# A change to a kernel

A Trainium2 kernel in raw Bass. Each change is traced through the code before it is run; then its result is given, and at the end why.

## The inputs

From the reference program:

~~~python
kernel_name = 'mk_vit_tower_cls_d1_tok_img1024_r4_d450f7'
~~~

The reference program's inputs, by name, type and shape:

~~~text
x: float32 [128, 3, 224, 224]
cls_tok: float32 [1, 1, 256]
L0_tok_W: float32 [256, 768]
L0_tok_b: float32 [256]
L0_attn_W_DQ: float32 [128, 16]
L0_attn_W_UQ: float32 [16, 128]
L0_attn_W_DKV: float32 [256, 16]
L0_attn_W_UKV: float32 [32, 256]
L0_attn_W_QR: float32 [64, 16]
L0_attn_W_KR: float32 [64, 16]
L0_attn_W_O: float32 [16, 16]
L0_attn_q_norm_w: float32 [16]
L0_attn_k_norm_w: float32 [16]
L0_ffn_cn_w1: float32 [256, 256]
L0_ffn_cn_b1: float32 [256]
L0_ffn_cn_w2: float32 [256, 128]
L0_ffn_cn_b2: float32 [128]
L0_ffn_cn_w3: float32 [128, 64]
L0_ffn_cn_b3: float32 [64]
L0_ffn_cn_w4: float32 [64, 1]
L0_ffn_cn_b4: float32 [1]
L0_ffn_gc_w1: float32 [256, 128]
L0_ffn_gc_b1: float32 [128]
L0_ffn_gc_w2: float32 [128, 64]
L0_ffn_gc_b2: float32 [64]
L0_ffn_gc_w3: float32 [64, 1]
L0_ffn_gc_b3: float32 [1]
L0_ffn_adaptive_range: float32 [1]
~~~

## The kernel

This version passes the check below. Parts that the changes do not touch are left out, as marked.

~~~python
from contextlib import ExitStack
import concourse.bass as bass
from concourse import mybir
F32 = mybir.dt.float32
BF16 = mybir.dt.bfloat16
F32R = mybir.dt.float32r
ALU = mybir.AluOpType
ACT = mybir.ActivationFunctionType
AX = mybir.AxisListType
P = 128
D = 256
FT = D // P
H = 16
HD = D // H
SLOT = 32
HG = H // 4
LN_EPS = 1e-5
RMS_EPS = 1.1920929e-07
NEG = -1e30
CYCLES = 3
LN_EXP_SET = 6
Q, K, V, R = range(4)
def build(nc, a, out):
    B, _, KT, NP = a["x"].shape
    T = NP + 1
    TS = [P, T - P]
    T1 = TS[1]
    TE = T + T % 2
    E1 = TE - P
    DL = a["wdq"].shape[0]
    NR = a["wqr"].shape[0]
# ... lines 32 to 34 left out
    h1_dram = nc.dram_tensor("h1_scratch", (B, T, D), F32, kind="Internal").ap()
    mx_dram = nc.dram_tensor("mx_scratch", (2, H, T), F32, kind="Internal").ap()
    ctx = ExitStack()
    with ctx:
        def sb(name, shape, dt=F32):
            return ctx.enter_context(nc.sbuf_tensor(name, shape, dt))
        def sem(name):
            return ctx.enter_context(nc.semaphore(name))
        ps = ctx.enter_context(nc.psum_tensor("ps", [P, 8, 512], F32))
        w_tok = sb("w_tok", [P, KT, D])
        tok_add = sb("tok_add", [P, 2, D])
        w_qkv = sb("w_qkv", [P, 4, 8, HD])
        wk_row = sb("wk_row", [P, HD])
        wq_row = sb("wq_row", [P, HD])
        ident = sb("ident", [P, P])
        ident_b = sb("ident_b", [P, P], BF16)
        ident_r = sb("ident_r", [P, P], F32R)
# ... lines 52 to 82 left out
        c_tf = sb("c_tf", [P, 1])
        c_gf = sb("c_gf", [P, 1])
        c_base = sb("c_base", [P, 1])
        xb = sb("xb", [P, 2, KT, T])
        h = sb("h", [P, 4, 2, D])
        h1 = sb("h1", [P, 2, 2, D])
        st = sb("st", [P, 2, 6])
# ... lines 90 to 109 left out
        with ExitStack() as first:
            def sb0(name, shape, dt=F32):
                return first.enter_context(nc.sbuf_tensor(name, shape, dt))
# ... lines 113 to 125 left out
        X = sb("X", [P, 2, 3, FT, N2])
# ... lines 127 to 138 left out
        SETS = ((0, 1, 2), (3, 4, 5))
        SBANK = (6, 7, 0, 1, 2, 3, 0, 1, 2, 3, 0, 1)
        W = (6, 7)
        KB, QB = (3, 4, 0, 5), (1, 2, 3, 4)
        HB = (4, 5)
        PB = ((4, 6), (7, 5))
        MB, CB = 0, (1, 2)
        s_w = sem("weights_loaded")
        s_blk = sem("qkv_blocks_loaded")
        s_cp = sem("pool_constants")
        s_cv = sem("dve_constants")
        s_k2 = sem("k2_spare_cleared")
        s_pw = sem("weight_products_ready")
        s_pwc = sem("weight_products_copied")
        x_loaded = [sem("x_loaded0"), sem("x_loaded1")]
        h1_stored = [sem("h1_stored0"), sem("h1_stored1")]
        tok_done = sem("tok_done")
        h_ready = sem("h_ready")
        bn_done = sem("bn_done")
        mv_ready = sem("mv_ready")
# ... lines 159 to 162 left out
        hnT_ready = sem("hnT_ready")
        qkv_done = sem("qkv_done")
        qkv_ready = sem("qkv_ready")
# ... lines 166 to 203 left out
        def two(name):
            return [sem(f"{name}_c{c}") for c in range(2)]
# ... lines 206 to 214 left out
        PAIRS = B // 4
        def pairs(eng, body):
            for i in range(PAIRS):
                body(i, i > 0, i < PAIRS - 1)
        def state(cyc):
            return 2 - cyc % 2 if cyc else 0
        block = ctx.enter_context(nc.Block())
        small_w = [
            (w_tok[:], a["w_tok"]),
            (tok_add[:, 0, :], a["tok_b"].partition_broadcast(P)),
            (tok_add[:, 1, :], a["tok_b"].partition_broadcast(P)),
            (wk_row[:], a["wk"].partition_broadcast(P)),
            (wq_row[:], a["wq"].partition_broadcast(P)),
            (wdq[:], a["wdq"]), (wuqT[:], a["wuqT"]), (wdkv[:], a["wdkv"]), (wukvT[:], a["wukvT"]),
            (wqr[:], a["wqr"]), (wkr[:], a["wkr"]), (woT[:], a["woT"]),
# ... lines 230 to 239 left out
            (gc_b2[:], a["gc_b2"].rearrange("(p o) -> p o", o=1)),
            (gc_b3[:, 0:1], a["gc_b3"].partition_broadcast(P)),
            (ar[:], a["ar"].partition_broadcast(P)),
        ]
        N_CV = 20
        N_W = 16 * (len(small_w) + 1)
        def images(eng, step):
            for n in range(-1, B + 3):
                step(n, n % 4)
        def there(m):
            return not isinstance(m, int) or 0 <= m < B
        def later(m, n):
            return not isinstance(m, int) or m >= n
        @block.sync
        def _(sp):
            for dst, src in small_w:
                sp.dma_start(dst, src).then_inc(s_w, 16)
            sp.wait_ge(s_w, N_W - 16)
            sp.dma_start(tok_add[0:1, 0, :], a["cls"]).then_inc(s_w, 16)
            def load_x(m, par):
                sp.dma_start(xb[:, par, :, 1:T], a["x"][m]).then_inc(x_loaded[par], 16)
            def store_h1(m, par):
                sp.wait_ge(h1_ready, m * 2 + 1)
                sp.dma_start(h1_dram[m, 0:P, :], h1[:, par, 0, :]).then_inc(h1_stored[par], 16)
                sp.wait_ge(h1_ready, m * 2 + 2)
                sp.dma_start(h1_dram[m, P:T, :], h1[0:T1, par, 1, :]).then_inc(h1_stored[par], 16)
            load_x(0, 0)
            load_x(1, 1)
            sp.wait_ge(s_cv, 1)
            sp.wait_ge(s_pwc, 5)
            for n in range(8):
                sp.dma_start(w_qkv[HD * n:HD * n + HD, :, n, :], small[:, :, :]).then_inc(s_blk, 16)
            sp.wait_ge(s_cv, N_CV)
            def pad(dst, src, pairs_, s):
                for c in range(2):
                    rows = slice(c * P // 2, c * P // 2 + P // 2)
                    sp.dma_start(dst[rows, c, pairs_, :].bitcast(F32), src[rows, pairs_, :].bitcast(F32)).then_inc(s, 16)
            def max_rows(m):
                sp.wait_ge(mxT_ready, m + 1)
                sp.dma_start(mx_dram[m % 2], mxT[:].bitcast(F32)).then_inc(mx_stored, 16)
                sp.wait_ge(mx_stored, m * 16 + 16)
                sp.wait_ge(qZ_loaded, m * 32 + 32)
                for c in range(2):
                    row = c * P // 2 + 3 * HD
                    sp.dma_start(qZ[row:row + 1, c, :, 0:T].bitcast(F32),
                                 mx_dram[m % 2:m % 2 + 1, c:H:2, :]).then_inc(mx_loaded, 16)
            def step(n, r):
                par = 1 - r % 2
                if there(n - 2):
                    max_rows(n - 2)
                if there(n - 3):
                    store_h1(n - 3, par)
                if there(n - 1):
                    for half in range(2):
                        sp.wait_ge(kT_ready, n * 4 + 2 * half - 2)
                        pad(kZ, kT[:, par], slice(4 * half, 4 * half + 4), kZ_loaded[half])
                    if there(n - 2):
                        sp.wait_ge(t_done, n * 12 - 12)
                    else:
                        sp.wait_ge(qT_ready, n * 4)
                    pad(qZ, qT, slice(0, H // 2), qZ_loaded)
                if there(n + 3):
                    sp.wait_ge(tok_done, n * 2 + 4)
                    load_x(n + 3, par)
            images(sp, step)
            for par in range(2):
                sp.wait_ge(h1_stored[par], 16 * B + 1)
            def load2(dst, i, c, s):
                for t in range(2):
                    src = h1_dram[:, t * P:t * P + TS[t], :].rearrange("(g n) p d -> g p n d", n=2)
                    sp.dma_start(dst[0:TS[t], c, t, :, :], src[i * 2 + c]).then_inc(s[c], 16)
# ... lines 311 to 313 left out
            def store_out(i, c):
                for t in range(2):
                    sp.wait_ge(y_ready[c], i * 2 + t + 1)
                    dst = out[:, t * P:t * P + TS[t], :].rearrange("(g n) p d -> g p n d", n=2)
                    sp.dma_start(dst[i * 2 + c], hk[0:TS[t], c, t, :, :]).then_inc(out_stored[c], 16)
            def next_hl(i):
                for c in range(2):
                    sp.wait_ge(hn2_ready[c], i * 4)
                    load2(hl, i, c, hl_loaded)
            def store_and_next_hk(i):
                for c in range(2):
                    store_out(i, c)
                    sp.wait_ge(out_stored[c], i * 32 + 32)
                    load2(hk, i + 1, c, hk_loaded)
# ... lines 328 to 338 left out
        def _(pool):
            g = nc.gpsimd
            g.memset(ident[:], 0.0).then_inc(s_cp, 1)
            g.memset(mask0[:], 0.0).then_inc(s_cp, 1)
            g.memset(mask1[:], 0.0).then_inc(s_cp, 1)
# ... lines 344 to 346 left out
            for par in range(2):
                g.memset(ve[:, par, :], 0.0).then_inc(h1_stored[par], 1)
            pool.wait_ge(s_cp, 6)
            g.affine_select(out=ident[:], in_=ident[:], compare_op=ALU.not_equal, fill=1.0, base=0,
# ... lines 351 to 357 left out
            def wait(semaphore, value):
                pool.wait_ge(semaphore, value).then_inc(pool_waits, 1)
            def norm(m, t):
                M = TS[t]
                n = m * 2 + t + 1
                wait(mv_ready, n)
                g.tensor_scalar(ve[:M, t, :], mv[:M, t, 1:2], LN_EPS, None, ALU.add).then_inc(ve_done, 1)
                pool.wait_ge(ve_done, n)
                g.tensor_tensor(rstd[:M, t, :], ve[:M, t, :], power[:M, 0:1], ALU.pow).then_inc(rstd_done, 1)
            def select(m, i):
                wait(e_done, m * 12 + 3 * i + 2)
                v = p0[:, i, :, 0:P]
                g.affine_select(out=v, in_=v, compare_op=ALU.is_ge, fill=0.0, base=0,
                                pattern=[[0, HG], [1, P]], channel_multiplier=-1).then_inc(m_done, 1)
                wait(e_done, m * 12 + 3 * i + 3)
                v = p1[:T1, i, :, :]
                g.affine_select(out=v, in_=v, compare_op=ALU.is_ge, fill=0.0, base=0,
                                pattern=[[0, HG], [1, T1]], channel_multiplier=-1).then_inc(m_done, 1)
            def k_weighted(m, r, t):
                M = TS[t]
                n = m * 2 + t + 1
                k = qkv[:M, r, t, K, :, 0:HD]
                wk = wk_row[:M, :].rearrange("p (o d) -> p o d", o=1).to_broadcast([M, H, HD])
                wait(qk_normed, n)
                g.tensor_tensor(k, k, wk, ALU.mult).then_inc(kw_done, 1)
                pool.wait_ge(kw_done, n)
                g.tensor_tensor(k, k, qkv[:M, r, t, R, :, 0:HD], ALU.add).then_inc(k_ready, 1)
            def k_low_part(m, r, t):
                M = TS[t]
                wait(k_high, m * 2 + t + 1)
                g.tensor_tensor(k2[:M, t, :, 2, :], qkv[:M, r, t, K, :, 0:HD], k2[:M, t, :, 0, :].bitcast(F32),
                                ALU.subtract).then_inc(k2_ready, 1)
            def q_low_part(m, r, t):
                M = TS[t]
                wait(q_high, m * 2 + t + 1)
                g.tensor_tensor(q2[:M, t, :, 1, :], qkv[:M, r, t, Q, :, 0:HD], q2[:M, t, :, 0, :].bitcast(F32),
                                ALU.subtract).then_inc(q2_ready, 1)
            def residual(m, r):
                for t in range(2):
                    M = TS[t]
                    pool.wait_ge(att_ready, m * 2 + t + 1)
                    if later(m, 2):
                        pool.wait_ge(h1_stored[r % 2], m * 16 - 16 * (r % 2) + 1)
                    g.tensor_tensor(h1[:M, r % 2, t, :], h[:M, r, t, :], att[:M, t, :], ALU.add)\
                     .then_inc(h1_ready, 1)
            def step(n, r):
                if there(n - 3):
                    residual(n - 3, (r + 1) % 4)
                if there(n):
                    k_weighted(n, r, 0)
                if there(n + 1):
                    norm(n + 1, 0)
                if there(n - 2):
                    select(n - 2, 0)
                    select(n - 2, 1)
                if there(n + 1):
                    norm(n + 1, 1)
                if there(n - 2):
                    select(n - 2, 2)
                    select(n - 2, 3)
                if there(n):
                    k_weighted(n, r, 1)
                    k_low_part(n, r, 0)
                    q_low_part(n, r, 0)
                    q_low_part(n, r, 1)
                    k_low_part(n, r, 1)
            pool.wait_ge(s_cv, N_CV)
            pool.wait_ge(s_w, N_W)
            images(pool, step)
            def norm2(i, c):
                wait(mv2_ready[c], i * 4 + 4)
                g.tensor_scalar(ve2[:, c, :], mv2[:, c, :, 1], LN_EPS, None, ALU.add).then_inc(ve2_done[c], 1)
                pool.wait_ge(ve2_done[c], i + 1)
                g.tensor_tensor(rstd2[:, c, :], ve2[:, c, :], power[:, 0:4], ALU.pow).then_inc(rstd2_done[c], 1)
# ... lines 432 to 435 left out
        def _(act):
            s = nc.scalar
            def copy(o, i_):
                return s.activation(o, i_, ACT.Copy)
            def exps(m, i):
                b0, b1, b2 = SETS[i % 2]
                for jj in range(2):
                    act.wait_ge(t_done, m * 12 + 3 * i + jj + 1)
                    s.activation(p0[:, i, 2 * jj:2 * jj + 2, :],
                                 ps[:, (b0, b1)[jj], 0:2 * TE].rearrange("p (a b) -> p a b", b=TE)[:, :, 0:T],
                                 ACT.Exp).then_inc(e_done, 1)
                act.wait_ge(t_done, m * 12 + 3 * i + 3)
                s.activation(p1[:T1, i, :, :], ps[:T1, b2, 0:4 * E1].rearrange("p (a b) -> p a b", b=E1)[:, :, 0:T1],
                             ACT.Exp).then_inc(e_done, 1)
            def hnT_copy(m, t):
                act.wait_ge(hnT_done, m * 2 + t + 1)
                a, b = t * P, t * P + TS[t]
                copy(hnT[:, :, a:b], ps[:, HB[t], 0:N2].rearrange("p (f n) -> p f n", f=FT)[:, :, a:b])\
                    .then_inc(hnT_ready, 1)
            def qkv_copy(m, r, t, g):
                M = TS[t]
                bank = ps[:M, PB[t][g], :]
                act.wait_ge(qkv_done, m * 4 + 2 * t + g + 1)
                s.activation(sq[:M, t].rearrange("p s (f g h) d -> p g (s f) (h d)", f=FT, g=2)[:, g],
                             bank[:, 0:D].rearrange("p (a e) -> p a e", a=4), ACT.Square).then_inc(sq_ready, 1)
                copy(qkv[:M, r, t, :, :, 0:HD].rearrange("p s (f g h) d -> p g (s f) h d", f=FT, g=2)[:, g],
                     bank.rearrange("p (a h d) -> p a h d", a=8, d=HD)).then_inc(qkv_ready, 1)
            def rms(m):
                act.wait_ge(ss_ready, m * 2 + 2)
                s.activation(ls[:], ss[:], ACT.Ln, bias=rms_eps[:, 0:1], scale=1.0 / HD).then_inc(ls_ready, 1)
                act.wait_ge(ls_ready, m + 1)
                s.activation(rs[:], ls[:], ACT.Exp, scale=-0.5).then_inc(rs_ready, 1)
            def q_high_part(m, r, t):
                M = TS[t]
                act.wait_ge(qk_normed, m * 2 + t + 1)
                x_ = qkv[:M, r, t, Q, :, 0:HD].rearrange("p h (o d) -> p h o d", o=1)
                copy(q2[:M, t, :, 0:3:2, :], x_.to_broadcast([M, H, 2, HD])).then_inc(q_high, 1)
            def ctx_copy(m, jj, done):
                act.wait_ge(pv_done, m * 2 + jj + 1)
                copy(ctxT[:, 2 * jj:2 * jj + 2, :], ps[:, W[jj], 0:N2].rearrange("p (a b) -> p a b", b=T))\
                    .then_inc(done, 1)
            def kT_copy(m, par, b):
                act.wait_ge(qk_transposed, m * 8 + b + 1)
                copy(kT[:, par, 2 * b:2 * b + 2, :], ps[:, KB[b], 0:2 * TE].rearrange("p (a b) -> p a b", b=TE))\
                    .then_inc(kT_ready, 1)
            def qT_copy(m, b):
                act.wait_ge(qk_transposed, m * 8 + 4 + b + 1)
                copy(qT[:, 2 * b:2 * b + 2, :], ps[:, QB[b], 0:2 * TE].rearrange("p (a b) -> p a b", b=TE))\
                    .then_inc(qT_ready, 1)
            def step(n, r):
                if there(n - 1):
                    kT_copy(n - 1, 1 - r % 2, 0)
                    kT_copy(n - 1, 1 - r % 2, 1)
                if there(n):
                    rms(n)
                if there(n - 1):
                    kT_copy(n - 1, 1 - r % 2, 2)
                    kT_copy(n - 1, 1 - r % 2, 3)
                if there(n - 1):
                    if there(n - 2):
                        act.wait_ge(qZ_loaded, n * 32 - 32)
                    qT_copy(n - 1, 0)
                    qT_copy(n - 1, 1)
                if there(n - 1):
                    qT_copy(n - 1, 2)
                    qT_copy(n - 1, 3)
                if there(n - 2):
                    for i in range(4):
                        exps(n - 2, i)
                if there(n + 1):
                    hnT_copy(n + 1, 0)
                if there(n):
                    q_high_part(n, r, 0)
                    q_high_part(n, r, 1)
                if there(n - 2):
                    ctx_copy(n - 2, 0, ctx0_ready)
                if there(n + 1):
                    hnT_copy(n + 1, 1)
                if there(n - 2):
                    ctx_copy(n - 2, 1, ctx1_ready)
                if there(n + 1):
                    for t in range(2):
                        for f in range(2):
                            qkv_copy(n + 1, (r + 1) % 4, t, f)
            s.add_instruction(mybir.InstLoadActFuncSet(name=nc.get_next_instruction_name(), ins=[], outs=[],
                                                       engine=s.engine, act_func_set_id=LN_EXP_SET))
            act.wait_ge(s_cv, N_CV)
            act.wait_ge(s_cp, 10)
            images(act, step)
            def x_copy(i, c):
                for f in range(FT):
                    act.wait_ge(x_done[c], i * 2 + f + 1)
                    copy(X[:, c, 0, f, :], ps[:, 4 * c + f, 0:N2]).then_inc(x_ready[c], 1)
            def gnet(i, c, l):
                act.wait_ge(g_done[c], i * 3 + l + 1)
                if l == 0:
                    s.activation(ga1[:, c, :], ps[:G1, 4 * c + 3, 0:2], ACT.Gelu, bias=gc_b1[:, 0:1],
                                 scale=1.0 / T).then_inc(g_ready[c], 1)
                elif l == 1:
                    s.activation(ga2[:, c, :], ps[:G2, 4 * c + 3, 0:2], ACT.Gelu, bias=gc_b2[:, 0:1])\
                     .then_inc(g_ready[c], 1)
                else:
                    s.activation(gth[:, c, :], ps[:, 4 * c + 3, 0:2], ACT.Tanh, bias=gc_b3[:, 1:2], scale=0.5)\
                     .then_inc(g_ready[c], 1)
# ... lines 540 to 595 left out
        def _(dve):
            v = nc.vector
            v.memset(w_qkv[:], 0.0).then_inc(s_cv, 1)
            v.memset(qkv[:], 0.0).then_inc(s_cv, 1)
            v.memset(xb[:, :, :, 0:1], 0.0).then_inc(s_cv, 1)
            v.memset(qZ[:].bitcast(F32), 0.0).then_inc(s_cv, 1)
            v.memset(kZ[:].bitcast(F32), 0.0).then_inc(s_cv, 1)
            v.memset(q2[:].bitcast(F32), 0.0).then_inc(s_cv, 1)
            v.memset(ss[:], 1.0).then_inc(s_cv, 1)
            v.memset(k2[:, :, :, 0:3, :].bitcast(F32), 0.0).then_inc(s_cv, 1)
            v.memset(k2[:, :, :, 3, :].bitcast(F32), 0.0).then_inc(s_k2, 1)
            dve.wait_ge(s_k2, 1)
            v.memset(k2[:, :, :, 3, 0:1].bitcast(F32), 1.0).then_inc(s_cv, 1)
            for b in W:
                v.memset(ps[:, b, :], 0.0).then_inc(s_cv, 1)
            dve.wait_ge(s_cv, 2)
            v.memset(qkv[:, :, :, V, :, HD:HD + 1].rearrange("p a t h o -> p (a t) h o"), 1.0).then_inc(s_cv, 1)
            dve.wait_ge(s_w, N_W)
            v.tensor_scalar(wq_row[:], wq_row[:], float(HD) ** -0.5, None, ALU.mult).then_inc(s_cv, 1)
            dve.wait_ge(s_cv, 13)
            v.tensor_tensor(wk_row[:], wk_row[:], wq_row[:], ALU.mult).then_inc(s_cv, 1)
            dve.wait_ge(s_cp, 10)
            v.memset(mv2[:], 1.0).then_inc(s_cv, 1)
            v.tensor_copy(ident_b[:], ident[:]).then_inc(s_cv, 1)
            v.tensor_copy(ident_r[:], ident[:]).then_inc(s_cv, 1)
            v.tensor_copy(cn_w4r[:], cn_w4[:, 0:1].to_broadcast([F3, P]))
            v.tensor_copy(gc_w3r[:], gc_w3[:, 0:1].to_broadcast([G2, P]))
            v.tensor_scalar(cn_b4[:, 1:2], cn_b4[:, 0:1], 0.5, None, ALU.mult)
            v.tensor_scalar(gc_b3[:, 1:2], gc_b3[:, 0:1], 0.5, None, ALU.mult)
            v.tensor_scalar(c_tf[:], sign[:], ar[:, 0:1], 0.3, ALU.mult, ALU.mult).then_inc(s_cv, 1)
            v.tensor_scalar(c_gf[:], sign[:], ar[:, 0:1], 0.7, ALU.mult, ALU.mult).then_inc(s_cv, 1)
            v.tensor_scalar(c_base[:], sign[:], 0.1, None, ALU.mult).then_inc(s_cv, 1)
            dve.wait_ge(s_pw, 4)
            v.tensor_copy(small[:, Q, :], ps[:HD, 0, 0:HD]).then_inc(s_pwc, 1)
# ... lines 630 to 633 left out
            v.tensor_copy(small[:, V, :], ps[:HD, 4, 0:HD]).then_inc(s_pwc, 1)
            def embed(m, par, t):
                M = TS[t]
                dve.wait_ge(tok_done, m * 2 + t + 1)
                if later(m, 4):
                    dve.wait_ge(h1_ready, m * 2 + t - 7)
                v.tensor_tensor(h[:M, par, t, :], ps[:M, W[t], 0:D], tok_add[:M, t, :], ALU.add)\
                 .then_inc(h_ready, 1)
            def stats(m, par, t):
                M = TS[t]
                n = m * 2 + t + 1
                dve.wait_ge(h_ready, n)
                v.bn_stats(st[:M, t, :], h[:M, par, t, :]).then_inc(bn_done, 1)
                dve.wait_ge(bn_done, n).then_inc(dve_waits, 1)
                v.bn_aggr(mv[:M, t, :], st[:M, t, :]).then_inc(mv_ready, 1)
            def hn_apply(m, par, t):
                M = TS[t]
                dve.wait_ge(rstd_done, m * 2 + t + 1)
                v.tensor_scalar(hn[:M, t, :], h[:M, par, t, :], mv[:M, t, 0:1], rstd[:M, t, :],
                                ALU.subtract, ALU.mult).then_inc(hn_ready, 1)
            def mxT_copy(m):
                dve.wait_ge(mx_transposed, m + 1)
                if m:
                    dve.wait_ge(mx_stored, m * 16)
                v.tensor_copy(mxT[:], ps[:H, MB, 0:T]).then_inc(mxT_ready, 1)
            def rms_sum(m, t):
                M = TS[t]
                dve.wait_ge(sq_ready, m * 4 + 2 * t + 2)
                v.tensor_reduce(ss[:M, t, :], sq[:M, t].rearrange("p s h d -> p (s h) d"), AX.X, ALU.add)\
                 .then_inc(ss_ready, 1)
            def rms_small(m):
                dve.wait_ge(ss_ready, m * 2 + 2)
                v.tensor_scalar(xh[:], ss[:], -0.5 / HD, -0.5 * RMS_EPS, ALU.mult, ALU.add).then_inc(xh_ready, 1)
                dve.wait_ge(rs_ready, m + 1)
                v.tensor_tensor(y2[:], rs[:], rs[:], ALU.mult).then_inc(y2_ready, 1)
                dve.wait_ge(xh_ready, m + 1)
                dve.wait_ge(y2_ready, m + 1)
                v.tensor_tensor(y2[:], y2[:], xh[:], ALU.mult).then_inc(y2x_ready, 1)
                dve.wait_ge(y2x_ready, m + 1)
                v.scalar_tensor_tensor(rms[:], y2[:], 1.5, rs[:], ALU.add, ALU.mult).then_inc(rms_ready, 1)
            def rms_mul(m, r_, t):
                M = TS[t]
                dve.wait_ge(rms_ready, m + 1)
                qk = qkv[:M, r_, t, Q:K + 1, :, 0:HD]
                r = rms[:M, t, :].rearrange("p (s h o) -> p s h o", s=2, o=1).to_broadcast([M, 2, H, HD])
                v.tensor_tensor(qk, qk, r, ALU.mult).then_inc(qk_normed, 1)
            def k_sum(m, r, t):
                M = TS[t]
                n = m * 2 + t + 1
                k = qkv[:M, r, t, K, :, 0:HD]
                dve.wait_ge(k_ready, n)
                if t == 0 and there(m - 1):
                    dve.wait_ge(qk_transposed, m * 8 - 4)
                k4 = k.rearrange("p h (o d) -> p h o d", o=1).to_broadcast([M, H, 2, HD])
                v.tensor_copy(k2[:M, t, :, 0:2, :], k4).then_inc(k_high, 1)
            def attend(m):
                for t in range(2):
                    M = TS[t]
                    c = ps[:M, CB[t], :].rearrange("p (h d) -> p h d", d=SLOT)
                    dve.wait_ge(ctx_transposed, m * 2 + t + 1)
                    v.reciprocal(rden[:M, t, :], c[:, :, HD]).then_inc(rden_done, 1)
                    dve.wait_ge(rden_done, m * 2 + t + 1)
                    if later(m, 1):
                        dve.wait_ge(h1_ready, m * 2 + t - 1)
                    r = rden[:M, t, :].rearrange("p (h o) -> p h o", o=1).to_broadcast([M, H, HD])
                    v.tensor_tensor(att[:M, t, :].rearrange("p (h d) -> p h d", d=HD), c[:, :, 0:HD], r,
                                    ALU.mult).then_inc(att_ready, 1)
            def maxima(m, i):
                n = m * 12 + 3 * i
                b0, b1, b2 = SBANK[3 * i:3 * i + 3]
                dve.wait_ge(s_done, n + 1)
                v.tensor_reduce(mx[:, 0, 4 * i:4 * i + 4], ps[:, b0, :].rearrange("p (a b) -> p a b", b=P),
                                AX.X, ALU.max, negate=True).then_inc(s_max, 1)
                for jj, b in enumerate((b1, b2)):
                    dve.wait_ge(s_done, n + 2 + jj)
                    v.tensor_reduce(mx[:T1, 1, 4 * i + 2 * jj:4 * i + 2 * jj + 2],
                                    ps[:T1, b, 0:2 * TE].rearrange("p (a b) -> p a b", b=TE),
                                    AX.X, ALU.max, negate=True).then_inc(s_max, 1)
            def step(n, r):
                xr = (r + 1) % 4
                if there(n):
                    rms_sum(n, 0)
                    rms_sum(n, 1)
                if there(n - 3):
                    attend(n - 3)
                if there(n):
                    rms_small(n)
                    rms_mul(n, r, 0)
                    rms_mul(n, r, 1)
                if there(n + 1):
                    embed(n + 1, xr, 0)
                    stats(n + 1, xr, 0)
                if there(n + 1):
                    hn_apply(n + 1, xr, 0)
                    embed(n + 1, xr, 1)
                    stats(n + 1, xr, 1)
                if there(n - 1):
                    maxima(n - 1, 0)
                if there(n + 1):
                    hn_apply(n + 1, xr, 1)
                if there(n - 1):
                    maxima(n - 1, 1)
                if there(n):
                    k_sum(n, r, 0)
                if there(n - 1):
                    maxima(n - 1, 2)
                if there(n):
                    k_sum(n, r, 1)
                if there(n - 1):
                    maxima(n - 1, 3)
                    mxT_copy(n - 1)
            images(dve, step)
            def stats2(i, c):
                dve.wait_ge(hl_loaded[c], i * 32 + 32)
                for k in range(4):
                    t, n = divmod(k, 2)
                    v.bn_stats(st2[:TS[t], c, k, :], hl[:TS[t], c, t, n, :]).then_inc(bn2_done[c], 1)
                dve.wait_ge(bn2_done[c], i * 4 + 4).then_inc(dve_waits, 1)
                for k in range(4):
                    M = TS[k // 2]
                    v.bn_aggr(mv2[:M, c, k, :], st2[:M, c, k, :]).then_inc(mv2_ready[c], 1)
            def apply2(i, c, first):
                dve.wait_ge(rstd2_done[c], i + 1)
                if not first:
                    dve.wait_ge(x_done[c], i * 2)
                for k in range(4):
                    t, n = divmod(k, 2)
                    M = TS[t]
                    v.tensor_scalar(hn2[:M, c, k, :], hl[:M, c, t, n, :], mv2[:M, c, k, 0:1],
                                    rstd2[:M, c, k:k + 1], ALU.subtract, ALU.mult).then_inc(hn2_ready[c], 1)
            def gsums(i, c):
                dve.wait_ge(x_ready[c], i * 2 + 2)
                v.tensor_reduce(gsum[:, c, :, :], X[:, c, 0, :, :].rearrange("p f (n t) -> p (f n) t", t=T), AX.X,
                                ALU.add).then_inc(gsum_ready[c], 1)
            def alphas(i, c):
                dve.wait_ge(g_ready[c], i * 3 + 3)
                v.tensor_scalar(alpha[:, c, :], gth[:, c, :], c_gf[:, 0:1], c_base[:, 0:1], ALU.mult, ALU.add)\
                 .then_inc(alpha_ready[c], 1)
            def update(i, c, cyc, first):
# ... lines 773 to 787 left out
                dve.wait_ge(u0_ready[c], n)
                v.tensor_tensor(new[:, 0, :], base[:, c, 0, :], u0[:, c, :], ALU.add).then_inc(x0_new[c], 1)
                v.scalar_tensor_tensor(u1[:, c, :], old[:, 0, :], c_tf[:, 0:1], th[:, c, :], ALU.mult, ALU.mult)\
                 .then_inc(u1_ready[c], 1)
# ... lines 792 to 794 left out
            def finish(i, c):
                dve.wait_ge(hk_loaded[c], i * 32 + 32)
                for t in range(2):
                    M = TS[t]
                    dve.wait_ge(y_done[c], i * 2 + t + 1)
                    y = hk[:M, c, t, :, :]
                    v.tensor_tensor(y, y, ps[:M, 4 * c + 2 + t, :].rearrange("p (n d) -> p n d", n=2), ALU.add)\
                     .then_inc(y_ready[c], 1)
# ... lines 803 to 838 left out
        def _(pe):
            t_ = nc.tensor
            pe.wait_ge(s_w, N_W)
            t_.matmul(ps[:HD, 0, 0:HD], wdq[:], wuqT[:], start=True, stop=True).then_inc(s_pw, 1)
            for c in range(2):
                mm = t_.matmul(ps[:HD, 1, 0:HD], wdkv[:, c, :], wukvT[:, c, 0:HD], start=c == 0, stop=c == 1)
# ... lines 845 to 847 left out
            mm.then_inc(s_pw, 1)
            t_.matmul(ps[:HD, 3, 0:HD], wkr[:], wqr[:], start=True, stop=True).then_inc(s_pw, 1)
            pe.wait_ge(s_pwc, 3)
            t_.matmul(ps[:HD, 4, 0:HD], a_v[:], woT[:], start=True, stop=True).then_inc(s_pw, 1)
            pe.wait_ge(s_cv, N_CV)
            pe.wait_ge(s_pwc, 5)
            pe.wait_ge(s_cp, 10)
            def tok(m, par, t, ks):
                M = TS[t]
                for k in ks:
                    mm = t_.matmul(ps[:M, W[t], 0:D], xb[:, par, k, t * P:t * P + M], w_tok[:, k, :],
                                   start=k == 0, stop=k == KT - 1)
                if KT - 1 in ks:
                    mm.then_inc(tok_done, 1)
            def mx_transpose(m):
                for t in range(2):
                    M = TS[t]
                    mm = t_.transpose(ps[:H, MB, t * P:t * P + M], mx[:M, t, :], ident[:M, :M])
                mm.then_inc(mx_transposed, 1)
            def hn_transpose(m, t):
                M = TS[t]
                pe.wait_ge(hn_ready, m * 2 + t + 1)
                for f in range(FT):
                    mm = t_.transpose(ps[:, HB[t], f * T + t * P:f * T + t * P + M],
                                      hn[:M, t, f * P:f * P + P], ident[:M, :M])
                mm.then_inc(hnT_done, 1)
            def project(m, t):
                M = TS[t]
                for f in range(FT):
                    for g in range(2):
                        rows = slice(g * P // 2, g * P // 2 + P // 2)
                        bank = ps[:M, PB[t][g], :].rearrange("p (s f e) -> p f s e", s=4, f=FT)
                        mm = t_.matmul(bank[:, f], hnT[rows, f, t * P:t * P + M],
                                       w_qkv[rows, :, 4 * g:4 * g + 4, :].rearrange("p s h d -> p s (h d)"),
                                       start=True, stop=True)
                        if f == FT - 1:
                            mm.then_inc(qkv_done, 1)
            def scoresT(m, par, i):
                n = m * 12 + 3 * i
                b0, b1, b2 = SETS[i % 2]
                def products(b, x_, j, keys, queries, last):
                    M, N = keys.stop - keys.start, queries.stop - queries.start
                    mm = t_.matmul(ps[:M, b, x_ * 2 * N:x_ * 2 * N + 2 * N].rearrange("p (a b) -> p a b", b=N),
                                   kT[:, par, j, keys], qZ[:, :, j, queries], start=x_ == 0, stop=last)
                    if last:
                        mm.then_inc(t_done, 1)
# ... lines 894 to 905 left out
            def pv(m, r, jj):
                pe.wait_ge(m_done, m * 8 + 4 * jj + 4)
                for j2 in range(2):
                    j = 2 * jj + j2
                    for i in range(4):
                        t_.matmul(ps[SLOT * i:SLOT * i + HD + 1, W[jj], j2 * T:j2 * T + T],
                                  qkv[:, r, 0, V, 4 * j + i, :], p0[:, j, i, :], start=True, stop=False,
                                  tile_position=(0, SLOT * i))
                    for i in range(4):
                        mm = t_.matmul(ps[SLOT * i:SLOT * i + HD + 1, W[jj], j2 * T + P:j2 * T + T],
                                       qkv[:T1, r, 1, V, 4 * j + i, :], p1[:T1, j, i, :], start=False, stop=True,
                                       tile_position=(0, SLOT * i))
                mm.then_inc(pv_done, 1)
            def qk_transpose(x2, banks, b):
                for j2 in range(2):
                    h = 2 * (2 * b + j2)
                    for t in range(2):
                        M = (P, E1)[t]
                        mm = t_.transpose(ps[:, banks[b], j2 * TE + t * P:j2 * TE + t * P + M].bitcast(F32R),
                                          x2[:M, t, h:h + 2, :, :].rearrange("p h s d -> p (h s d)"),
                                          ident_r[:M, :M])
                mm.then_inc(qk_transposed, 1)
            def ctx_transpose(m, t):
                M = TS[t]
                for j in range(4):
                    mm = t_.transpose(ps[:M, CB[t], j * P:j * P + P], ctxT[:, j, t * P:t * P + M], ident[:, :])
                mm.then_inc(ctx_transposed, 1)
            def scores(m, i):
                for u in range(3):
                    use = 3 * i + u
                    b = SBANK[use]
                    if use < 2 and there(m + 2):
                        pe.wait_ge(h_ready, m * 2 + 5 + use)
                    elif 2 <= use < 6 and there(m - 1):
                        pe.wait_ge(e_done, m * 12 + use - 7)
                    elif use >= 6:
                        pe.wait_ge(s_max, m * 12 + use - 3)
                    if u == 0:
                        for x_ in range(2):
# ... lines 945 to 949 left out
                    else:
                        j = 2 * i + u - 1
                        bank = ps[:T1, b, 0:2 * TE].rearrange("p (a b) -> p a b", b=TE)
                        t_.matmul(bank, qT[:, j, P:T], kZ[:, :, j, :], start=True, stop=False)
                        t_.matmul(bank[:, :, P:TE], ident_b[:T1, :T1], mask1[:T1], start=False, stop=True)\
                          .then_inc(s_done, 1)
            def step(n, r):
                m, o, x = n - 1, n - 2, n + 1
                xpar = 1 - r % 2
                def embed_part(t, part):
                    if there(x):
                        if part == 0:
                            if t == 0:
                                pe.wait_ge(x_loaded[xpar], x * 8 + 16 - 8 * xpar)
                            if there(n):
                                pe.wait_ge(qkv_ready, n * 4 + 2 + t)
                        tok(x, xpar, t, (2 * part, 2 * part + 1))
                if there(m):
                    pe.wait_ge(k2_ready, n * 2)
                    qk_transpose(k2, KB, 0)
                    if there(n):
                        pe.wait_ge(qkv_ready, n * 4 + 1)
                    qk_transpose(k2, KB, 1)
                embed_part(0, 0)
                if there(m):
# ... lines 975 to 977 left out
                    if there(n):
                        pe.wait_ge(qkv_ready, n * 4 + 4)
                    qk_transpose(k2, KB, 3)
                elif there(n):
                    pe.wait_ge(qkv_ready, n * 4 + 4)
                embed_part(0, 1)
                if there(n - 3):
# ... lines 985 to 1020 left out
                if there(o):
                    if there(m):
                        pe.wait_ge(s_max, n * 12 - 11)
                    elif there(x):
                        pe.wait_ge(h_ready, x * 2 + 1)
                    pv(o, (r + 2) % 4, 0)
                if there(x):
                    hn_transpose(x, 1)
                if there(o):
                    if there(m):
                        pe.wait_ge(s_max, n * 12 - 10)
                    elif there(x):
                        pe.wait_ge(h_ready, x * 2 + 2)
                    pv(o, (r + 2) % 4, 1)
                if there(m):
                    pe.wait_ge(kZ_loaded[1], n * 32)
                    scores(m, 2)
                if there(x):
                    if isinstance(n, int) and n == -1:
                        pe.wait_ge(s_blk, 128)
                    pe.wait_ge(hnT_ready, x * 2 + 1)
                    if there(o):
                        pe.wait_ge(ctx0_ready, n - 1)
                    project(x, 0)
# ... lines 1045 to 1060 left out
            def x_transpose(i, c):
                pe.wait_ge(hn2_ready[c], i * 4 + 4)
                for f in range(FT):
                    for k in range(4):
                        t, n = divmod(k, 2)
                        M = TS[t]
                        mm = t_.transpose(ps[:, 4 * c + f, n * T + t * P:n * T + t * P + M],
                                          hn2[:M, c, k, f * P:f * P + P], ident[:M, :M])
                    mm.then_inc(x_done[c], 1)
# ... lines 1070 to 1081 left out
            def layer(i, c, cyc, l, prev=True, nxt=True):
# ... lines 1083 to 1104 left out
                elif l == 2:
                    pe.wait_ge(l_ready[c], n + 3)
                    pe.wait_ge(g_ready[c], i * 3 + 6 if last and nxt and c else i * 3 + 4 if last and nxt else i * 3 + 3)
                    t_.matmul(ps[:F3, 4 * c + 3, 0:N2], cn_w3[:], a2[:, c, :], start=True, stop=True)\
                      .then_inc(l_done[c], 1)
# ... lines 1110 to 1113 left out
            def y_transpose(i, c, nxt):
# ... lines 1115 to 1118 left out
                for t in range(2):
                    M = TS[t]
# ... lines 1121 to 1166 left out
def kernel(**inputs):
    import numpy as np
    import concourse.bacc as bacc
    from concourse.bass_utils import run_bass_kernel_spmd
    def lay(name, prefix="L0_"):
        return np.asarray(inputs[prefix + name])
    x = np.asarray(inputs["x"])
    B, C, Hh, Ww = x.shape
    S = 16
    gh, gw = Hh // S, Ww // S
    KT = C * S * S // P
    patches = x.reshape(B, C, gh, S, gw, S).transpose(0, 1, 3, 5, 2, 4).reshape(B, KT, P, gh * gw)
    w = lay("tok_W")
    arrays = {
        "x": patches.transpose(0, 2, 1, 3),
        "cls": np.asarray(inputs["cls_tok"]).reshape(1, D),
        "w_tok": w.T.reshape(KT, P, D).transpose(1, 0, 2),
        "tok_b": lay("tok_b"),
        "wdq": lay("attn_W_DQ"), "wuqT": lay("attn_W_UQ").T,
        "wdkv": lay("attn_W_DKV").reshape(2, P, HD).transpose(1, 0, 2),
        "wukvT": lay("attn_W_UKV").T.reshape(2, P, 2 * HD).transpose(1, 0, 2),
        "wqr": lay("attn_W_QR"), "wkr": lay("attn_W_KR"), "woT": lay("attn_W_O").T,
        "wq": lay("attn_q_norm_w"), "wk": lay("attn_k_norm_w"), "ar": lay("ffn_adaptive_range"),
    }
    for n in ("cn_w1", "cn_b1", "cn_w2", "cn_b2", "cn_w3", "cn_b3", "cn_w4", "cn_b4",
# ... lines 1192 to 1196 left out
    for n, arr in arrays.items():
        arr = np.ascontiguousarray(arr)
        feeds[f"in_{n}"] = arr
        aps[n] = nc.dram_tensor(f"in_{n}", arr.shape, mybir.dt.from_np(arr.dtype), kind="ExternalInput").ap()
    shape = (B, gh * gw + 1, D)
    out = nc.dram_tensor("out", shape, F32, kind="ExternalOutput").ap()
# ... lines 1203 to 1206 left out
~~~

## The check

Each version is built for the chip and then run in the instruction-level simulator with its race detector on. The run must end, and the outputs must be finite and agree with the reference within bounds. A version can fail by a data race, a semaphore race, a deadlock, NaN or inf, wrong values, a read of memory that it has not written, or a refusal by the build. The simulator fills memory that was never written with NaN and refuses most reads of bytes that still belong to an earlier tile.

## Change 1, to the kernel above

~~~diff
--- before.py
+++ after.py
@@ -42,7 +42,8 @@
             return ctx.enter_context(nc.semaphore(name))
         ps = ctx.enter_context(nc.psum_tensor("ps", [P, 8, 512], F32))
         w_tok = sb("w_tok", [P, KT, D])
-        tok_add = sb("tok_add", [P, 2, D])
+        tok_bT = sb("tok_bT", [P, FT])
+        clsT = sb("clsT", [P, FT])
         w_qkv = sb("w_qkv", [P, 4, 8, HD])
         wk_row = sb("wk_row", [P, HD])
         wq_row = sb("wq_row", [P, HD])
@@ -83,7 +84,8 @@
         c_tf = sb("c_tf", [P, 1])
         c_gf = sb("c_gf", [P, 1])
         c_base = sb("c_base", [P, 1])
-        xb = sb("xb", [P, 2, KT, T])
+        xb = sb("xb", [P, 2, KT, NP])
+        hT = sb("hT", [P, 2, FT, T])
         h = sb("h", [P, 4, 2, D])
         h1 = sb("h1", [P, 2, 2, D])
         st = sb("st", [P, 2, 6])
@@ -152,7 +154,9 @@
         s_pwc = sem("weight_products_copied")
         x_loaded = [sem("x_loaded0"), sem("x_loaded1")]
         h1_stored = [sem("h1_stored0"), sem("h1_stored1")]
-        tok_done = sem("tok_done")
+        tok_done = sem("tokT_done")
+        hT_ready = sem("hT_ready")
+        h_transposed = sem("h_transposed")
         h_ready = sem("h_ready")
         bn_done = sem("bn_done")
         mv_ready = sem("mv_ready")
@@ -221,8 +225,8 @@
         block = ctx.enter_context(nc.Block())
         small_w = [
             (w_tok[:], a["w_tok"]),
-            (tok_add[:, 0, :], a["tok_b"].partition_broadcast(P)),
-            (tok_add[:, 1, :], a["tok_b"].partition_broadcast(P)),
+            (tok_bT[:], a["tok_bT"]),
+            (clsT[:], a["clsT"]),
             (wk_row[:], a["wk"].partition_broadcast(P)),
             (wq_row[:], a["wq"].partition_broadcast(P)),
             (wdq[:], a["wdq"]), (wuqT[:], a["wuqT"]), (wdkv[:], a["wdkv"]), (wukvT[:], a["wukvT"]),
@@ -241,10 +245,10 @@
             (gc_b3[:, 0:1], a["gc_b3"].partition_broadcast(P)),
             (ar[:], a["ar"].partition_broadcast(P)),
         ]
-        N_CV = 20
-        N_W = 16 * (len(small_w) + 1)
+        N_CV = 21
+        N_W = 16 * len(small_w)
         def images(eng, step):
-            for n in range(-1, B + 3):
+            for n in range(-2, B + 3):
                 step(n, n % 4)
         def there(m):
             return not isinstance(m, int) or 0 <= m < B
@@ -254,10 +258,8 @@
         def _(sp):
             for dst, src in small_w:
                 sp.dma_start(dst, src).then_inc(s_w, 16)
-            sp.wait_ge(s_w, N_W - 16)
-            sp.dma_start(tok_add[0:1, 0, :], a["cls"]).then_inc(s_w, 16)
             def load_x(m, par):
-                sp.dma_start(xb[:, par, :, 1:T], a["x"][m]).then_inc(x_loaded[par], 16)
+                sp.dma_start(xb[:, par, :, :], a["x"][m]).then_inc(x_loaded[par], 16)
             def store_h1(m, par):
                 sp.wait_ge(h1_ready, m * 2 + 1)
                 sp.dma_start(h1_dram[m, 0:P, :], h1[:, par, 0, :]).then_inc(h1_stored[par], 16)
@@ -298,9 +300,9 @@
                     else:
                         sp.wait_ge(qT_ready, n * 4)
                     pad(qZ, qT, slice(0, H // 2), qZ_loaded)
-                if there(n + 3):
-                    sp.wait_ge(tok_done, n * 2 + 4)
-                    load_x(n + 3, par)
+                if there(n + 4) and n >= -2:
+                    sp.wait_ge(tok_done, n * 2 + 6)
+                    load_x(n + 4, r % 2)
             images(sp, step)
             for par in range(2):
                 sp.wait_ge(h1_stored[par], 16 * B + 1)
@@ -403,18 +405,14 @@
             def step(n, r):
                 if there(n - 3):
                     residual(n - 3, (r + 1) % 4)
+                if there(n + 1):
+                    norm(n + 1, 0)
+                    norm(n + 1, 1)
                 if there(n):
                     k_weighted(n, r, 0)
-                if there(n + 1):
-                    norm(n + 1, 0)
                 if there(n - 2):
-                    select(n - 2, 0)
-                    select(n - 2, 1)
-                if there(n + 1):
-                    norm(n + 1, 1)
-                if there(n - 2):
-                    select(n - 2, 2)
-                    select(n - 2, 3)
+                    for i in range(4):
+                        select(n - 2, i)
                 if there(n):
                     k_weighted(n, r, 1)
                     k_low_part(n, r, 0)
@@ -597,7 +595,6 @@
             v = nc.vector
             v.memset(w_qkv[:], 0.0).then_inc(s_cv, 1)
             v.memset(qkv[:], 0.0).then_inc(s_cv, 1)
-            v.memset(xb[:, :, :, 0:1], 0.0).then_inc(s_cv, 1)
             v.memset(qZ[:].bitcast(F32), 0.0).then_inc(s_cv, 1)
             v.memset(kZ[:].bitcast(F32), 0.0).then_inc(s_cv, 1)
             v.memset(q2[:].bitcast(F32), 0.0).then_inc(s_cv, 1)
@@ -611,8 +608,10 @@
             dve.wait_ge(s_cv, 2)
             v.memset(qkv[:, :, :, V, :, HD:HD + 1].rearrange("p a t h o -> p (a t) h o"), 1.0).then_inc(s_cv, 1)
             dve.wait_ge(s_w, N_W)
+            for b in range(2):
+                v.tensor_copy(hT[:, b, :, 0], clsT[:]).then_inc(s_cv, 1)
             v.tensor_scalar(wq_row[:], wq_row[:], float(HD) ** -0.5, None, ALU.mult).then_inc(s_cv, 1)
-            dve.wait_ge(s_cv, 13)
+            dve.wait_ge(s_cv, 14)
             v.tensor_tensor(wk_row[:], wk_row[:], wq_row[:], ALU.mult).then_inc(s_cv, 1)
             dve.wait_ge(s_cp, 10)
             v.memset(mv2[:], 1.0).then_inc(s_cv, 1)
@@ -634,11 +633,16 @@
             v.tensor_copy(small[:, V, :], ps[:HD, 4, 0:HD]).then_inc(s_pwc, 1)
             def embed(m, par, t):
                 M = TS[t]
-                dve.wait_ge(tok_done, m * 2 + t + 1)
+                dve.wait_ge(h_transposed, m * 2 + 2)
                 if later(m, 4):
                     dve.wait_ge(h1_ready, m * 2 + t - 7)
-                v.tensor_tensor(h[:M, par, t, :], ps[:M, W[t], 0:D], tok_add[:M, t, :], ALU.add)\
-                 .then_inc(h_ready, 1)
+                v.tensor_copy(h[:M, par, t, :], ps[:M, W[1], t * D:t * D + D]).then_inc(h_ready, 1)
+            def embed_copy(m, buf, ft):
+                dve.wait_ge(tok_done, m * 2 + ft + 1)
+                if m >= 2:
+                    dve.wait_ge(h_transposed, m * 2 - 2)
+                v.tensor_scalar(hT[:, buf, ft, 1:T], ps[:, W[ft], 0:NP], tok_bT[:, ft:ft + 1], None,
+                                ALU.add).then_inc(hT_ready, 1)
             def stats(m, par, t):
                 M = TS[t]
                 n = m * 2 + t + 1
@@ -716,21 +720,27 @@
                     rms_sum(n, 1)
                 if there(n - 3):
                     attend(n - 3)
+                if there(n + 1):
+                    embed(n + 1, xr, 0)
+                    embed(n + 1, xr, 1)
                 if there(n):
                     rms_small(n)
+                if there(n + 1):
+                    stats(n + 1, xr, 0)
+                    stats(n + 1, xr, 1)
+                if there(n):
                     rms_mul(n, r, 0)
                     rms_mul(n, r, 1)
                 if there(n + 1):
-                    embed(n + 1, xr, 0)
-                    stats(n + 1, xr, 0)
+                    hn_apply(n + 1, xr, 0)
+                if there(n + 2):
+                    embed_copy(n + 2, r % 2, 0)
                 if there(n + 1):
-                    hn_apply(n + 1, xr, 0)
-                    embed(n + 1, xr, 1)
-                    stats(n + 1, xr, 1)
+                    hn_apply(n + 1, xr, 1)
+                if there(n + 2):
+                    embed_copy(n + 2, r % 2, 1)
                 if there(n - 1):
                     maxima(n - 1, 0)
-                if there(n + 1):
-                    hn_apply(n + 1, xr, 1)
                 if there(n - 1):
                     maxima(n - 1, 1)
                 if there(n):
@@ -852,13 +862,20 @@
             pe.wait_ge(s_cv, N_CV)
             pe.wait_ge(s_pwc, 5)
             pe.wait_ge(s_cp, 10)
-            def tok(m, par, t, ks):
-                M = TS[t]
+            def tok(m, par, ft, ks):
                 for k in ks:
-                    mm = t_.matmul(ps[:M, W[t], 0:D], xb[:, par, k, t * P:t * P + M], w_tok[:, k, :],
+                    mm = t_.matmul(ps[:, W[ft], 0:NP], w_tok[:, k, ft * P:ft * P + P], xb[:, par, k, :],
                                    start=k == 0, stop=k == KT - 1)
                 if KT - 1 in ks:
                     mm.then_inc(tok_done, 1)
+            def h_transpose(m, buf):
+                pe.wait_ge(hT_ready, m * 2 + 2)
+                for t in range(2):
+                    M = TS[t]
+                    for ft in range(FT):
+                        mm = t_.transpose(ps[:M, W[1], t * D + ft * P:t * D + ft * P + P],
+                                          hT[:, buf, ft, t * P:t * P + M], ident[:, :])
+                    mm.then_inc(h_transposed, 1)
             def mx_transpose(m):
                 for t in range(2):
                     M = TS[t]
@@ -934,8 +951,10 @@
                 for u in range(3):
                     use = 3 * i + u
                     b = SBANK[use]
-                    if use < 2 and there(m + 2):
-                        pe.wait_ge(h_ready, m * 2 + 5 + use)
+                    if use < 2 and there(m + 3):
+                        pe.wait_ge(hT_ready, m * 2 + 7 + use)
+                    elif use == 1 and there(m + 2):
+                        pe.wait_ge(h_ready, m * 2 + 6)
                     elif 2 <= use < 6 and there(m - 1):
                         pe.wait_ge(e_done, m * 12 + use - 7)
                     elif use >= 6:
@@ -954,16 +973,21 @@
                         t_.matmul(bank[:, :, P:TE], ident_b[:T1, :T1], mask1[:T1], start=False, stop=True)\
                           .then_inc(s_done, 1)
             def step(n, r):
-                m, o, x = n - 1, n - 2, n + 1
-                xpar = 1 - r % 2
-                def embed_part(t, part):
-                    if there(x):
-                        if part == 0:
-                            if t == 0:
-                                pe.wait_ge(x_loaded[xpar], x * 8 + 16 - 8 * xpar)
+                m, o, x, y = n - 1, n - 2, n + 1, n + 2
+                ypar = r % 2
+                def embed_part(ft, part):
+                    if there(y):
+                        if part == 0 and ft == 0:
+                            pe.wait_ge(x_loaded[ypar], y * 8 + 16 - 8 * ypar)
                             if there(n):
-                                pe.wait_ge(qkv_ready, n * 4 + 2 + t)
-                        tok(x, xpar, t, (2 * part, 2 * part + 1))
+                                pe.wait_ge(qkv_ready, n * 4 + 2)
+                        elif part == 0 and there(x):
+                            pe.wait_ge(h_ready, x * 2 + 2)
+                        tok(y, ypar, ft, (2 * part, 2 * part + 1))
+                if there(x):
+                    if there(n):
+                        pe.wait_ge(qkv_ready, n * 4 + 3)
+                    h_transpose(x, 1 - r % 2)
                 if there(m):
                     pe.wait_ge(k2_ready, n * 2)
                     qk_transpose(k2, KB, 0)
@@ -1021,16 +1045,12 @@
                 if there(o):
                     if there(m):
                         pe.wait_ge(s_max, n * 12 - 11)
-                    elif there(x):
-                        pe.wait_ge(h_ready, x * 2 + 1)
                     pv(o, (r + 2) % 4, 0)
                 if there(x):
                     hn_transpose(x, 1)
                 if there(o):
                     if there(m):
                         pe.wait_ge(s_max, n * 12 - 10)
-                    elif there(x):
-                        pe.wait_ge(h_ready, x * 2 + 2)
                     pv(o, (r + 2) % 4, 1)
                 if there(m):
                     pe.wait_ge(kZ_loaded[1], n * 32)
@@ -1179,9 +1199,9 @@
     w = lay("tok_W")
     arrays = {
         "x": patches.transpose(0, 2, 1, 3),
-        "cls": np.asarray(inputs["cls_tok"]).reshape(1, D),
+        "clsT": np.asarray(inputs["cls_tok"]).reshape(-1, P).T,
         "w_tok": w.T.reshape(KT, P, D).transpose(1, 0, 2),
-        "tok_b": lay("tok_b"),
+        "tok_bT": lay("tok_b").reshape(-1, P).T,
         "wdq": lay("attn_W_DQ"), "wuqT": lay("attn_W_UQ").T,
         "wdkv": lay("attn_W_DKV").reshape(2, P, HD).transpose(1, 0, 2),
         "wukvT": lay("attn_W_UKV").T.reshape(2, P, 2 * HD).transpose(1, 0, 2),
~~~

### Trace

1. The diff, hunk by hunk.
- Buffers: `tok_add` is replaced by `tok_bT` and `clsT` [P, FT]; `xb` shrinks to NP columns; `hT` [P, 2, FT, T] is new.
- Semaphores: `hT_ready` and `h_transposed` are new.
- Setup: the `small_w` entries change; N_CV becomes 21; N_W loses 16; `images` starts at -2; the `cls` DMA and its wait go.
- SP: `load_x(n + 4, r % 2)` behind `tok_done`.
- Pool: both `norm` calls move before `k_weighted`; the selects are grouped.
- DVE: the `xb` memset goes, two `hT` copies come, a wait of 13 becomes 14; `embed` copies from bank 7; `embed_copy` is new; the step is reordered.
- PE: `tok` is turned over (banks 6, 7); `h_transpose` writes bank 7; waits change in `scores`, `embed_part` and before `pv`.
- Host: `clsT` and `tok_bT` arrays.

2. Constant counts. In order, `s_cv` gets w_qkv, qkv, qZ, kZ, q2, ss (6), k2 (7), the k2 ones (8), two W banks (10), V ones (11), two `hT` copies (13), wq_row (14). `dve.wait_ge(s_cv, 14)` therefore covers wq_row. Then come wk_row 15, mv2 16, ident_b 17, ident_r 18 and three constants: 21. `small_w` keeps its length and the extra DMA is gone, so N_W matches.

3. Values. `w_tok[:, k, ft * P:ft * P + P]` is stationary and `xb[:, par, k, :]` moving, giving [features, patches]. The bias is a [P, 1] scalar for feature ft*P+p, and `.reshape(-1, P).T` lays it out so. Column 0 of both `hT` buffers is `clsT`, after `dve.wait_ge(s_w, N_W)`; `embed_copy` writes only 1:T. The old row 0 was zero patches plus `cls`, the same value. The transpose puts feature block ft at t*D+ft*P, ending at 512 columns: one bank. The operands are F32 with F32 `ident`, and DVE may read PSUM. Values and shapes hold.

4. Input slots. At n=-2, y=0 and ypar=0: the wait is 0*8+16-0=16, the first load. At n=-1, y=1: 8+16-8=16 on slot 1. At n=4, y=6: 64, the fourth even load. SP at n=-2 waits `tok_done` 2, so image 0 is consumed before `load_x(2, 0)`. At n=B-4 the condition `there(n + 4)` stops further loads.

5. `hT` reuse. `embed_copy(2, 0, .)` waits `h_transposed` 2, which both groups of `h_transpose(0)` raise. For m=6 the wait is 10, images 0 to 4. `h_transpose(m)` waits `hT_ready` 2m+2. Both directions are closed.

6. Could the reordered DVE and Pool steps deadlock? In step n, `embed(n+1)` waits for `h_transpose`, first on PE, which needs `qkv_ready` n*4+3 from ACT's step n-1. Its `h1_ready` wait needs `residual(n-3)`, first on Pool, after `attend(n-3)`, earlier on DVE. Pool's `norm` needs `stats`, which DVE reaches after `rms_small`; besides `ss_ready` from `rms_sum(n, .)`, first on DVE, ACT's `rms(n)` needs only the first two kT copies, whose PE transposes precede the `h_ready` wait. `embed_copy` waits for `tok(y)`, which needs the embeds. No cycle shows in the printed lines.

7. Bank 7 at step start. `PB[1][0]` is 7, third in ACT's copy order, so `qkv_ready` n*4+3 covers it for `h_transpose`. Then `tok(y, ., 1, .)` overwrites bank 7 after `h_ready` x*2+2, both embeds. Bank 6 for ft=0 is covered by `qkv_ready` n*4+2. At n=-2 there is no earlier tenant beyond the memsets that N_CV covers.

8. Who protects tok(y) in banks 6 and 7 until `embed_copy(y)` has read it? With m present, `scores(m, 0)` waits `hT_ready` m*2+7+use. With m=n-1 this is 2y+1 for bank 6 and 2y+2 for bank 7. At n=1, y=3: 7 and 8. At a middle step n=4, y=6: 13 and 14. At n=B-2 there is no y, and use 1 waits `h_ready` of x instead. These trips are safe.

9. What replaces that wait when m is absent, at n=-1 and n=0? There `scores` and `pv` do not run, and the next printed writer of these banks is `project(x, .)`, with PB = ((4, 6), (7, 5)). At n=-1, x=0 and y=1.
For bank 6, PE passes `hn_transpose(x, 1)` before `project(x, 0)`. That waits `hn_ready` 2, from `hn_apply(0, ., 1)`. DVE issues `embed_copy(1, 1, 0)` before that instruction. The Trainium skill's page "PSUM — Partial Sum Buffer" calls the VectorE queue strict FIFO, so the bank 6 read precedes it, provided completion follows that order.

10. For bank 7 DVE issues, in this order, `hn_apply(n + 1, xr, 1)` and then `embed_copy(n + 2, r % 2, 1)`. The second reads `ps[:, W[1], 0:NP]`, bank 7, and its only signal is `hT_ready` 4. PE's second-tile projection writes `ps[:M, PB[1][0], :]`, also bank 7. Its data comes by hn_apply(0,1), `hn_ready` 2, hn_transpose, `hnT_done` 2, ACT's `hnT_copy(0, 1)`, `hnT_ready` 2. That chain begins before `embed_copy(1, 1, 1)` and says nothing about its finish.

11. Could an omitted line order them? The `project(x, 1)` call lies in left-out lines, which the diff leaves unchanged. They cannot name `hT_ready`, a new semaphore; its PE waits in the diff are in `h_transpose` and `scores`. At n=-1 the next `h_transpose` is in step 0, after step -1's projections. An older semaphore would have to be raised by DVE after `embed_copy(1, 1, 1)`. The next such instruction is `rms_sum(0, 0)`, which needs `sq_ready` 2 from `project(0, 0)`, and its consumer is the RMS chain; before the change nothing needed such a wait ahead of the second projection, because bank 7 then held tok(x), already consumed for `hn`. Closure by an unseen line is improbable, though not excluded by sight.

12. At n=0 the same holds: x=1, y=2, m=-1. `embed_copy(2, 0, 1)` signals `hT_ready` 6, and `project(1, 1)` depends on `hn_apply(1, ., 1)`, one instruction earlier on DVE. ACT's `q_high_part(0, ...)` waits `qk_normed`, raised still earlier. No order arises.

13. In time, the copy probably ends before the longer route through PE and ACT reaches the projection, so values may come out right. That is timing, not order. The Trainium skill's PSUM page says a TensorE write and a VectorE read in one bank and quadrant are not arbitrated and must be semaphore-guarded by bank and quadrant.

14. Remaining places. The removed `elif there(x)` waits before `pv` needed o present, m absent and x present, which no integer n gives. SBUF grows by about 1 KiB at most. `h` slots keep their `h1_ready` wait.

15. Weighing. Values, counts and progress hold. The one fault is the unordered read of bank 7 by `embed_copy(y, ., 1)` against the second projection in the prologue steps n=-1 and n=0, where `scores` supplies no `hT_ready` wait. The forecast is a data race reported there; the residual doubt is the left-out call site and whether the detector needs an actual overlap.

Verdict before the run: it fails with a data race (chance of passing: 27 in 100).

### Result

The version failed with a data race.

~~~text
PsumBankConflict: PSUM bank conflict (core 0): PE WRITE(ps) and the earlier DVE READ(ps) both use PSUM bank 7, partitions 0-31, and nothing orders them: the earlier instruction is DVE instruction #43 and engine PE is only synchronized with DVE instructions through #42.
Prior Instruction I-21040 : DVE TensorScalarPtr wait:S[tokT_done]>=4 out=[dt.float32@hT_set+592:[[788, 128], [1, 196]]] in=[dt.float32@ps_set+3584:[[4096, 128], [1, 196]], dt.float32@tok_bT_set+1:[[2, 128], [1, 1]]] op0=AluOpType.add reverse0=False op1=AluOpType.bypass reverse1=False apply_transpose=False is_tensor_scalar_addr=False is_scalar_tensor_tensor=False is_tensor_tensor_scan=False negate_second_output=False  update:S[hT_ready]++1
Current Instruction I-35840 :  PE Matmult wait:S[hnT_ready]>=2 out=[dt.float32@ps_set+3584:[[4096, 69], [128, 4], [1, 64]]] in=[dt.float32@w_qkv_set:[[512, 64], [128, 4], [1, 64]], dt.float32@hnT_set+128:[[394, 64], [1, 69]]] start_tensor_calc=True stop_tensor_calc=True tile_size=(64, 128) tile_position=(0, 0) 
~~~

## Trying a fix

Steps 10 to 13 found it: DVE #43 is `embed_copy(1, 1, 1)` reading bank 7, #42 is `hn_apply(0, 1, 1)`, and the 69-row PE Matmult is `project(0, 1)`. PE needs `hT_ready` 2y+2 before projecting at n=-1 and n=0.

~~~diff
--- before.py
+++ after.py
@@ -1057,4 +1057,6 @@
                     scores(m, 2)
                 if there(x):
+                    if there(y) and not there(m):
+                        pe.wait_ge(hT_ready, y * 2 + 2)
                     if isinstance(n, int) and n == -1:
                         pe.wait_ge(s_blk, 128)
~~~

PE now waits for `hT_ready` 4 at n=-1 and 6 at n=0 before either projection, so both bank reads are finished. Later steps with y have the same count from `scores`. A deadlock would need `tok(y, ypar, 1, .)` after this point; its last call site is left out, but the wait in `scores(m, 0)` makes an earlier place likely. A second, hidden fault of the reordering is the main doubt. Chance of passing: 84 in 100.

The patched version passed the check.

The pass confirms that the missing order is gone and that the added wait causes no deadlock; the patched version was not run on a chip. It cures the fault. The try's `hn_apply(0, 1, 1)` should be `hn_apply(0, 0, 1)`, since `xr = (r + 1) % 4` is 0. The forecast's case against a deadlock rested on a left-out `tok` call; the pass shows that this call does not come after the new wait. In both steps `project(x, 0)` can no longer overlap the bank 7 copy. Issuing that copy before `hn_apply(n + 1, xr, 1)` would put it under the `hn_ready` wait; that was not tested, and it needs the left-out `tok` call to come before `hn_transpose(x, 1)`.

## Why change 1 failed

The Trainium skill's page "PSUM — Partial Sum Buffer" decides the case: a TensorE write and a VectorE read in one bank and quadrant need a semaphore between them, because the chip does not arbitrate. Before change 1, bank 7 held tok(x), whose reader `embed` fed `stats` and `hn_apply`, so the projection's own data chain protected it. Whether the short copy would still be running on a chip is timing, and was not tested.

The trace in hindsight. Step 10 decided it, naming the pair, the bank and the chain of waits between them. Step 9's account of bank 6 holds too, since the copy from that bank is issued before `hn_apply(0, 0, 1)`.

Step 11 rested partly on left-out lines around the second `project` call; the first result shows that no wait there ordered the pair. The doubt in step 15, whether the detector needs a real overlap, is answered by the message's "nothing orders them". The first run stopped before it could report the n=0 case of step 12; the condition in the patched version covers it as well, but no run tested it alone.

To carry over. When a pipeline stage that shares a PSUM bank is moved one image earlier, check the prologue steps where the unit carrying its reader's wait does not yet run. A wait on the instruction just before the reader on the same engine does not cover the reader.
